# A change to a kernel

A Trainium2 kernel in raw Bass. Each change is traced through the code before it is run; then its result is given, and at the end why.

## The inputs

From the reference program:

~~~python
kernel_name = 'mk_dlrm_tower_d1_rec_r8_2b502e'
~~~

The reference program's inputs, by name, type and shape:

~~~text
r_dense_features: float32 [512, 128]
ids: int32 [512, 26]
tbl_0: float32 [12500, 128]
tbl_1: float32 [12500, 128]
tbl_2: float32 [1000, 128]
tbl_3: float32 [125000, 128]
tbl_4: float32 [1250, 128]
tbl_5: float32 [12500, 128]
tbl_6: float32 [1250, 128]
tbl_7: float32 [12500, 128]
tbl_8: float32 [1250, 128]
tbl_9: float32 [12500, 128]
tbl_10: float32 [1000, 128]
tbl_11: float32 [12500, 128]
tbl_12: float32 [1000, 128]
tbl_13: float32 [1000, 128]
tbl_14: float32 [1250, 128]
tbl_15: float32 [1000, 128]
tbl_16: float32 [1000, 128]
tbl_17: float32 [12500, 128]
tbl_18: float32 [1250, 128]
tbl_19: float32 [12500, 128]
tbl_20: float32 [1250, 128]
tbl_21: float32 [1250, 128]
tbl_22: float32 [1250, 128]
tbl_23: float32 [1250, 128]
tbl_24: float32 [1000, 128]
tbl_25: float32 [1000, 128]
W_top1: float32 [607, 512]
b_top1: float32 [512]
W_top2: float32 [512, 256]
b_top2: float32 [256]
W_top3: float32 [256, 1]
~~~

## The kernel

This version passes the check below.

~~~python
from contextlib import ExitStack
import numpy as np
import concourse.bass as bass
from concourse import mybir
F32 = mybir.dt.float32
F16 = mybir.dt.float16
BF16 = mybir.dt.bfloat16
I32 = mybir.dt.int32
ALU = mybir.AluOpType
ACT = mybir.ActivationFunctionType
P = 128
BATCH = 512
D = 128
TABLES = 26
SLOTS = TABLES + 1
SLOT_PITCH = 32
HID1, HID2 = 512, 256
TILES = BATCH // P
RESIDENT = 6
GATHERED = TABLES - RESIDENT
GROUP = 4
LOAD_GROUPS = [range(f, min(f + GROUP, GATHERED)) for f in range(0, GATHERED, GROUP)]
NG = len(LOAD_GROUPS)
T_BANKS = 5
ROWS_PER_PART = 8
MAX_RESIDENT_ROWS = 2048
LATE = 3
QUADS = 4
MATMULS = P // QUADS
CHUNK = 4
CHUNKS = MATMULS // CHUNK
PROD_BANKS = 5
PROD_W = QUADS * SLOTS
PROD_ROWS = (QUADS - 1) * SLOT_PITCH + SLOTS
HALF = (SLOTS - 1) // 2
ROW_PITCH = 40
K_ROWS = 9
K_PAIRS = K_ROWS * HALF
K_TILES = SLOTS // K_ROWS
AFTER_DENSE, AFTER_PAIRS, AFTER_LAYER1, AFTER_LAYER2 = range(4)
FILL = [[0, 1, 2, 3]] * (TILES - 2) + [[0]]
LOOKUPS = [(r, slice(0, BATCH if r < RESIDENT - LATE else BATCH - P)) for r in range(RESIDENT)]
LOOKUPS += [(r, slice(BATCH - P, BATCH)) for r in range(RESIDENT - LATE, RESIDENT)]
LATE_AFTER = {1: RESIDENT, 2: RESIDENT + 1, 3: RESIDENT + 2}
WARM_UP = 9
B1, B2, W3, ROW_ID = 0, HID1 // P, HID1 // P + HID2 // P, HID1 // P + 2 * (HID2 // P)
N_COLS = ROW_ID + ROWS_PER_PART
def build(nc, dense_t, ids, resident_ids, resident, gathered, w1_pairs, w1_dense, w2, columns, out):
    part_rows = resident[0].shape[0] // ROWS_PER_PART
    assert all(t.shape[0] == part_rows * ROWS_PER_PART <= MAX_RESIDENT_ROWS for t in resident)
    assert part_rows <= P
    with ExitStack() as ctx:
        def sb(name, shape, dt=F32):
            return ctx.enter_context(nc.sbuf_tensor(name, shape, dt))
        def sem(name):
            return ctx.enter_context(nc.semaphore(name))
        ids_sb = sb("ids_sb", [P, TILES, GATHERED], I32)
        emb = sb("emb", [P, 2, GATHERED, D])
        ident = sb("ident", [P, P])
        table = sb("table", [part_rows, RESIDENT, ROWS_PER_PART * D])
        rest = sb("rest", [part_rows, LATE, ROWS_PER_PART * D])
        low = sb("low", [part_rows, LATE, ROWS_PER_PART, D], BF16)
        ids_i = sb("ids_i", [part_rows, RESIDENT, BATCH], I32)
        ids_h = sb("ids_h", [part_rows, 2, BATCH], F16)
        mask = sb("mask", [part_rows, LATE, ROWS_PER_PART, BATCH], BF16)
        known = sb("known", [D, 1 + RESIDENT, BATCH])
        xT = sb("xT", [D, 2, MATMULS, QUADS, SLOT_PITCH])
        inter = sb("inter", [P, SLOTS, MATMULS])
        inter_s = sb("inter_s", [P, SLOTS * (ROW_PITCH + 1) + 1])
        pairs_s = sb("pairs_s", [P, K_TILES, K_PAIRS])
        pairs = sb("pairs", [P, K_TILES, P])
        w1p_sb = sb("w1p_sb", [P, K_TILES, HID1])
        w1d_sb = sb("w1d_sb", [P, 2, HID1])
        w1_sum = sb("w1_sum", [P, HID1])
        w2_sb = sb("w2_sb", [P, HID1 // P, HID2])
        col_sb = sb("col_sb", [P, N_COLS])
        h1 = sb("h1", [P, HID1 // P, P])
        h2 = sb("h2", [P, HID2 // P, P])
        first = sb("first", [1, 2])
        y_row = sb("y_row", [1, BATCH])
        bank = [ctx.enter_context(nc.psum_tensor(f"bank{i}", [P, 512], F32)) for i in range(8)]
        p_bank = bank[2:2 + PROD_BANKS]
        look_bank = [p_bank[0], p_bank[1]]
        t_bank = [p_bank[3], p_bank[4], bank[7], bank[0], bank[1]]
        pt_bank = p_bank[0:K_TILES]
        l1_bank = [bank[0], bank[1]]
        l2_bank = [p_bank[0], p_bank[1]]
        y_bank = p_bank[2]
        s_ids = sem("s_ids")
        s_idb = [sem(f"s_idb{r}") for r in range(RESIDENT)]
        s_table = [sem(f"s_table{r}") for r in range(RESIDENT)]
        s_dense = sem("s_dense")
        s_w1p = sem("s_w1p")
        s_w1d = sem("s_w1d")
        s_w2 = sem("s_w2")
        s_col = sem("s_col")
        s_gather = [[sem(f"s_gather{b}_{g}") for g in range(NG)] for b in range(2)]
        s_first = sem("s_first")
        s_zero = sem("s_zero")
        s_ident = sem("s_ident")
        s_pad = sem("s_pad")
        s_clear = sem("s_clear")
        s_w1sum = sem("s_w1sum")
        s_idh = sem("s_idh")
        s_mask = sem("s_mask")
        s_rest = sem("s_rest")
        s_low = sem("s_low")
        s_look = sem("s_look")
        s_known = sem("s_known")
        s_tr = sem("s_tr")
        s_pack = [sem(f"s_pack{g}") for g in range(NG)]
        s_pack_known = sem("s_pack_known")
        s_prod = sem("s_prod")
        s_take_dve = sem("s_take_dve")
        s_take_act = sem("s_take_act")
        s_blk = sem("s_blk")
        s_wrap = sem("s_wrap")
        s_pick_dve = sem("s_pick_dve")
        s_pick_act = sem("s_pick_act")
        s_ptr = sem("s_ptr")
        s_pair_dve = sem("s_pair_dve")
        s_pair_act = sem("s_pair_act")
        s_l1 = sem("s_l1")
        s_h1_act = sem("s_h1_act")
        s_h1_dve = sem("s_h1_dve")
        s_l2 = sem("s_l2")
        s_h2_act = sem("s_h2_act")
        s_h2_dve = sem("s_h2_dve")
        s_l3 = sem("s_l3")
        s_y = sem("s_y")
        s_out = sem("s_out")
        blocks = inter_s[:, 0:SLOTS * ROW_PITCH].rearrange("s (g f) -> s g f", f=ROW_PITCH)
        def upper_halves(words):
            return words.bitcast(BF16).rearrange("p (k d two) -> p k d two", k=ROWS_PER_PART, two=2)[:, :, :, 1]
        def by_row(words):
            return words.rearrange("p (k d) -> p k d", k=ROWS_PER_PART)
        def partners(k):
            first = (ROW_PITCH + 1) * K_ROWS * k + 1
            rows = inter_s[:, first:first + K_ROWS * (ROW_PITCH + 1)]
            return rows.rearrange("s (g f) -> s g f", g=K_ROWS)[:, :, 0:HALF]
        def picked(k):
            return pairs_s[:, k, :].rearrange("s (g f) -> s g f", g=K_ROWS)
        def slots(t, first, n):
            return xT[:, t % 2, :, :, first:first + n].rearrange("d j q f -> d q j f")
        def pack(t, g):
            n = len(LOAD_GROUPS[g])
            return (slots(t, 1 + RESIDENT + LOAD_GROUPS[g].start, n),
                    t_bank[g % T_BANKS][:, 0:n * P].rearrange("d (f q j) -> d q j f", f=n, q=QUADS))
        def take(c, q):
            rows = slice(32 * q, 32 * q + SLOTS)
            src = p_bank[c % PROD_BANKS][rows, 0:CHUNK * PROD_W].rearrange("p (j n) -> p j n", j=CHUNK)
            src = src[:, :, q * SLOTS:(q + 1) * SLOTS].rearrange("p j g -> p g j")
            return inter[rows, :, CHUNK * c:CHUNK * (c + 1)], src
        block = ctx.enter_context(nc.Block())
        @block.sync
        def _(sp):
            sp.dma_start(ids_sb[:], ids.rearrange("(t s) f -> s t f", s=P)).then_inc(s_ids, 16)
            for r in range(RESIDENT):
                if r >= 1:
                    sp.dma_start(ids_i[:, r, :], resident_ids[r].partition_broadcast(part_rows)).then_inc(s_idb[r], 16)
                sp.dma_start(table[:, r, :], resident[r].rearrange("(p k) d -> p (k d)", k=ROWS_PER_PART)
                             ).then_inc(s_table[r], 16)
            sp.dma_start(known[:, 0, :], dense_t).then_inc(s_dense, 16)
            sp.dma_start(w1d_sb[:], w1_dense.rearrange("(c p) n -> p c n", p=P)).then_inc(s_w1d, 16)
            sp.dma_start(w1p_sb[0:K_PAIRS], w1_pairs.rearrange("(k p) n -> p k n", p=K_PAIRS)).then_inc(s_w1p, 16)
            sp.dma_start(w2_sb[:], w2.rearrange("(c p) n -> p c n", p=P)).then_inc(s_w2, 16)
            sp.wait_ge(s_y, TILES)
            sp.dma_start(out.rearrange("b o -> o b"), y_row[:]).then_inc(s_out, 16)
            sp.wait_ge(s_out, 16)
        @block.gpsimd
        def _(pool):
            nc.gpsimd.memset(ident[:], 0.0).then_inc(s_zero, 1)
            pool.wait_ge(s_zero, 1)
            nc.gpsimd.affine_select(out=ident[:], in_=ident[:], compare_op=ALU.not_equal, fill=1.0, base=0,
                                    pattern=[[-1, P]], channel_multiplier=1).then_inc(s_ident, 1)
            for b in range(2):
                nc.gpsimd.memset(xT[:, b, :, :, SLOTS:SLOT_PITCH], 0.0).then_inc(s_pad, 1)
            pool.wait_ge(s_ids, 16)
            for t in range(TILES):
                for g in range(NG):
                    if t >= 2:
                        pool.wait_ge(s_tr, NG * (t - 2) + g + 1)
                    for f in LOAD_GROUPS[g]:
                        nc.gpsimd.indirect_dma_start(
                            out=emb[:, t % 2, f, :], out_offset=None, in_=gathered[f],
                            in_offset=bass.IndirectOffsetOnAxis(ap=ids_sb[:, t, f:f + 1], axis=0),
                        ).then_inc(s_gather[t % 2][g], 16)
        @block.tensor
        def _(pe):
            def look_up(n):
                r, samples = LOOKUPS[n]
                dst = look_bank[n % 2][:, 0:samples.stop - samples.start]
                if n >= 2:
                    pe.wait_ge(s_known, n - 1)
                pe.wait_ge(s_table[r], 16)
                for part in range(3):
                    if part == 1:
                        pe.wait_ge(s_rest, r + 1)
                    if part == 2:
                        pe.wait_ge(s_low, r + 1)
                    src = [upper_halves(table[:, r, :]), upper_halves(rest[:, r % LATE, :]), low[:, r % LATE]][part]
                    for k in range(ROWS_PER_PART):
                        if part == 0:
                            pe.wait_ge(s_mask, r * ROWS_PER_PART + k + 1)
                        mm = nc.tensor.matmul(dst, src[:, k, :], mask[:, r % LATE, k, samples],
                                              start=(part == 0 and k == 0),
                                              stop=(part == 2 and k == ROWS_PER_PART - 1))
                mm.then_inc(s_look, 1)
            def turn(t, g):
                if t >= 1 and g in (0, 1):
                    pe.wait_ge(s_take_dve, (t - 1) * CHUNKS + g + 4)
                    pe.wait_ge(s_take_act, (t - 1) * CHUNKS + g + 4)
                if t >= 1 and g in (3, 4):
                    pe.wait_ge((s_h1_act, s_h1_dve)[g - 3], t)
                if g >= T_BANKS:
                    pe.wait_ge(s_pack[g - T_BANKS], t + 1)
                pe.wait_ge(s_gather[t % 2][g], (t // 2 + 1) * 16 * len(LOAD_GROUPS[g]))
                for i, f in enumerate(LOAD_GROUPS[g]):
                    mm = nc.tensor.transpose(t_bank[g % T_BANKS][:, i * P:(i + 1) * P],
                                             emb[:, t % 2, f, :], ident[:])
                mm.then_inc(s_tr, 1)
            def fill(t, place):
                if t + 1 < TILES and place < len(FILL[t]):
                    turn(t + 1, FILL[t][place])
            def interact(t):
                pe.wait_ge(s_pad, 2)
                pe.wait_ge(s_pack_known, t + 1)
                for g in range(NG):
                    pe.wait_ge(s_pack[g], t + 1)
                if t >= 1:
                    pe.wait_ge(s_y, t)
                for c in range(CHUNKS):
                    if c >= PROD_BANKS:
                        pe.wait_ge(s_take_dve, t * CHUNKS + c - PROD_BANKS + 1)
                        pe.wait_ge(s_take_act, t * CHUNKS + c - PROD_BANKS + 1)
                    for i in range(CHUNK):
                        x = xT[:, t % 2, c * CHUNK + i, :, :]
                        mm = nc.tensor.matmul(p_bank[c % PROD_BANKS][0:PROD_ROWS, i * PROD_W:(i + 1) * PROD_W],
                                              x.rearrange("d q f -> d (q f)")[:, 0:PROD_ROWS], x[:, :, 0:SLOTS],
                                              start=True, stop=True)
                    mm.then_inc(s_prod, 1)
            def mlp(t):
                pe.wait_ge(s_w1sum, 1)
                pe.wait_ge(s_w1p, 16)
                def layer1(n, weights, x, last):
                    return nc.tensor.matmul(l1_bank[n // 2][:, (n % 2) * P:(n % 2 + 1) * P],
                                            weights[:, n * P:(n + 1) * P], x,
                                            start=(weights is w1_sum and n % 2 == 0), stop=last,
                                            skip_group_check=True)
                for n in range(HID1 // P):
                    layer1(n, w1_sum, known[:, 0, t * P:(t + 1) * P], False)
                fill(t, AFTER_DENSE)
                for k in range(K_TILES):
                    if k == K_TILES - 1:
                        pe.wait_ge(s_pick_dve, t + 1)
                    else:
                        pe.wait_ge(s_pick_act, t * 2 + k + 1)
                    nc.tensor.transpose(pt_bank[k][0:K_PAIRS, 0:P], pairs_s[:, k, :], ident[:]).then_inc(s_ptr, 1)
                    if k == 0:
                        fill(t, AFTER_PAIRS)
                pe.wait_ge(s_pair_act, t * 2 + 1)
                for n in range(HID1 // P):
                    layer1(n, w1p_sb[0:K_PAIRS, 0, :], pairs[0:K_PAIRS, 0, :], False)
                for n in range(HID1 // P):
                    for k in range(1, K_TILES):
                        if n == 0 and k == 1:
                            pe.wait_ge(s_pair_act, t * 2 + 2)
                        elif n == 0:
                            pe.wait_ge(s_pair_dve, t + 1)
                        mm = layer1(n, w1p_sb[0:K_PAIRS, k, :], pairs[0:K_PAIRS, k, :], k == K_TILES - 1)
                    if n % 2:
                        mm.then_inc(s_l1, 1)
                fill(t, AFTER_LAYER1)
                pe.wait_ge(s_w2, 16)
                for half in range(2):
                    pe.wait_ge((s_h1_act, s_h1_dve)[half], t + 1)
                    for m in range(HID2 // P):
                        for c in (2 * half, 2 * half + 1):
                            mm = nc.tensor.matmul(l2_bank[m][:, 0:P], w2_sb[:, c, m * P:(m + 1) * P], h1[:, c, :],
                                                  start=(c == 0), stop=(c == HID1 // P - 1))
                        if half == 1:
                            mm.then_inc(s_l2, 1)
                fill(t, AFTER_LAYER2)
                for m in range(HID2 // P):
                    pe.wait_ge((s_h2_act, s_h2_dve)[m], t + 1)
                    mm = nc.tensor.matmul(y_bank[0:1, 0:P], col_sb[:, W3 + m:W3 + m + 1], h2[:, m, :],
                                          start=(m == 0), stop=(m == HID2 // P - 1))
                mm.then_inc(s_l3, 1)
            pe.wait_ge(s_ident, 1)
            for _ in range(WARM_UP):
                nc.tensor.matmul(look_bank[1][:, 0:P], ident[:], ident[:], start=True, stop=True)
            for r in range(RESIDENT - 1):
                look_up(r)
            for g in range(NG):
                turn(0, g)
            look_up(RESIDENT - 1)
            for t in range(TILES):
                interact(t)
                mlp(t)
                if t + 1 < TILES:
                    for g in range(len(FILL[t]), NG):
                        turn(t + 1, g)
                        if t + 1 == TILES - 1 and g in LATE_AFTER:
                            look_up(LATE_AFTER[g])
        @block.vector
        def _(dve):
            def pack_group(t, g):
                dve.wait_ge(s_tr, t * NG + g + 1)
                if t >= 2:
                    dve.wait_ge(s_prod, (t - 1) * CHUNKS)
                nc.vector.tensor_copy(*pack(t, g)).then_inc(s_pack[g], 1)
            def fill(t, place):
                if t + 1 < TILES and place < len(FILL[t]):
                    pack_group(t + 1, FILL[t][place])
            nc.vector.memset(first[:], 0.0).then_inc(s_first, 1)
            nc.vector.memset(inter[:], 0.0).then_inc(s_clear, 1)
            dve.wait_ge(s_col, 16)
            for r in range(RESIDENT):
                dve.wait_ge(s_idh, r + 1)
                if r >= LATE:
                    dve.wait_ge(s_look, r - LATE + 1)
                for k in range(ROWS_PER_PART):
                    nc.vector.tensor_scalar(mask[:, r % LATE, k, :], ids_h[:, r % 2, :],
                                            col_sb[0:part_rows, ROW_ID + k:ROW_ID + k + 1], None,
                                            ALU.is_equal).then_inc(s_mask, 1)
                dve.wait_ge(s_table[r], 16)
                nc.vector.tensor_tensor(by_row(rest[:, r % LATE, :]), by_row(table[:, r, :]),
                                        upper_halves(table[:, r, :]), ALU.subtract).then_inc(s_rest, 1)
                dve.wait_ge(s_rest, r + 1)
                nc.vector.tensor_tensor(low[:, r % LATE], by_row(rest[:, r % LATE, :]),
                                        upper_halves(rest[:, r % LATE, :]), ALU.subtract).then_inc(s_low, 1)
            for g in range(0, NG, 2):
                pack_group(0, g)
            dve.wait_ge(s_w1d, 16)
            nc.vector.tensor_tensor(w1_sum[:], w1d_sb[:, 0, :], w1d_sb[:, 1, :], ALU.add).then_inc(s_w1sum, 1)
            dve.wait_ge(s_clear, 1)
            for t in range(TILES):
                for c in range(CHUNKS):
                    dve.wait_ge(s_prod, t * CHUNKS + c + 1)
                    for q in (0, 1):
                        last = nc.vector.tensor_copy(*take(c, q))
                    last.then_inc(s_take_dve, 1)
                dve.wait_ge(s_take_dve, (t + 1) * CHUNKS)
                dve.wait_ge(s_take_act, (t + 1) * CHUNKS)
                if t >= 1:
                    dve.wait_ge(s_pick_act, t * 2)
                for rows in (slice(0, K_ROWS), slice(K_ROWS, SLOTS)):
                    nc.vector.transpose(blocks[:, rows, 0:MATMULS], inter[:, rows, :]).then_inc(s_blk, 1)
                dve.wait_ge(s_blk, 2 * t + 2)
                nc.vector.tensor_copy(blocks[:, SLOTS - HALF:SLOTS, SLOTS:SLOTS + HALF],
                                      blocks[:, SLOTS - HALF:SLOTS, 0:HALF]).then_inc(s_wrap, 1)
                dve.wait_ge(s_wrap, t + 1)
                nc.vector.tensor_copy(picked(2), partners(2)).then_inc(s_pick_dve, 1)
                fill(t, AFTER_DENSE)
                dve.wait_ge(s_ptr, t * K_TILES + 3)
                nc.vector.tensor_copy(pairs[0:K_PAIRS, 2, :], pt_bank[2][0:K_PAIRS, 0:P]).then_inc(s_pair_dve, 1)
                dve.wait_ge(s_l1, t * 2 + 2)
                for n in (2, 3):
                    last = nc.vector.tensor_scalar(h1[:, n, :], l1_bank[1][:, (n - 2) * P:(n - 1) * P],
                                                   col_sb[:, B1 + n:B1 + n + 1], 0.0, ALU.add, ALU.max)
                last.then_inc(s_h1_dve, 1)
                fill(t, AFTER_LAYER1)
                dve.wait_ge(s_l2, t * 2 + 2)
                nc.vector.tensor_scalar(h2[:, 1, :], l2_bank[1][:, 0:P], col_sb[:, B2 + 1:B2 + 2], 0.0,
                                        ALU.add, ALU.max).then_inc(s_h2_dve, 1)
                if t + 1 < TILES:
                    for g in range(0, NG, 2):
                        if g not in FILL[t]:
                            pack_group(t + 1, g)
        @block.scalar
        def _(act):
            def pack_group(t, g):
                act.wait_ge(s_tr, t * NG + g + 1)
                if t >= 2:
                    act.wait_ge(s_prod, (t - 1) * CHUNKS)
                nc.scalar.copy(*pack(t, g)).then_inc(s_pack[g], 1)
            def fill(t, place):
                if t + 1 < TILES and place < len(FILL[t]):
                    pack_group(t + 1, FILL[t][place])
            def pack_known(t):
                if t >= 2:
                    act.wait_ge(s_prod, (t - 1) * CHUNKS)
                nc.scalar.copy(slots(t, 0, 1 + RESIDENT),
                               known[:, :, t * P:(t + 1) * P].rearrange("d f (q j) -> d q j f", q=QUADS)
                               ).then_inc(s_pack_known, 1)
            def keep(n):
                r, samples = LOOKUPS[n]
                act.wait_ge(s_look, n + 1)
                nc.scalar.copy(known[:, 1 + r, samples],
                               look_bank[n % 2][:, 0:samples.stop - samples.start]).then_inc(s_known, 1)
            act.dma_start(ids_i[:, 0, :], resident_ids[0].partition_broadcast(part_rows)).then_inc(s_idb[0], 16)
            act.dma_start(col_sb[:], columns).then_inc(s_col, 16)
            act.wait_ge(s_first, 1)
            nc.scalar.activation(first[0:1, 1:2], first[0:1, 0:1], ACT.Relu)
            for r in range(RESIDENT):
                act.wait_ge(s_idb[r], 16)
                if r >= 2:
                    act.wait_ge(s_mask, (r - 1) * ROWS_PER_PART)
                nc.scalar.copy(ids_h[:, r % 2, :], ids_i[:, r, :]).then_inc(s_idh, 1)
                if r >= 2:
                    keep(r - 2)
            keep(RESIDENT - 2)
            for g in range(1, NG, 2):
                pack_group(0, g)
            keep(RESIDENT - 1)
            act.wait_ge(s_known, RESIDENT)
            act.wait_ge(s_dense, 16)
            pack_known(0)
            for t in range(TILES):
                if t == 0:
                    act.wait_ge(s_clear, 1)
                else:
                    act.wait_ge(s_blk, 2 * t)
                for c in range(CHUNKS):
                    act.wait_ge(s_prod, t * CHUNKS + c + 1)
                    for q in (2, 3):
                        last = nc.scalar.copy(*take(c, q))
                    last.then_inc(s_take_act, 1)
                for k in (0, 1):
                    if k == 0:
                        act.wait_ge(s_blk, 2 * t + 1)
                    else:
                        act.wait_ge(s_wrap, t + 1)
                    nc.scalar.copy(picked(k), partners(k)).then_inc(s_pick_act, 1)
                    act.wait_ge(s_ptr, t * K_TILES + k + 1)
                    nc.scalar.copy(pairs[0:K_PAIRS, k, :], pt_bank[k][0:K_PAIRS, 0:P]).then_inc(s_pair_act, 1)
                fill(t, AFTER_PAIRS)
                act.wait_ge(s_l1, t * 2 + 1)
                for n in (0, 1):
                    last = nc.scalar.activation(h1[:, n, :], l1_bank[0][:, n * P:(n + 1) * P], ACT.Relu,
                                                bias=col_sb[:, B1 + n:B1 + n + 1])
                last.then_inc(s_h1_act, 1)
                if t + 2 < TILES:
                    pack_known(t + 1)
                act.wait_ge(s_l2, t * 2 + 1)
                nc.scalar.activation(h2[:, 0, :], l2_bank[0][:, 0:P], ACT.Relu,
                                     bias=col_sb[:, B2:B2 + 1]).then_inc(s_h2_act, 1)
                fill(t, AFTER_LAYER2)
                act.wait_ge(s_l3, t + 1)
                nc.scalar.copy(y_row[0:1, t * P:(t + 1) * P], y_bank[0:1, 0:P]).then_inc(s_y, 1)
                if t + 1 < TILES:
                    for g in range(1, NG, 2):
                        if g not in FILL[t]:
                            pack_group(t + 1, g)
                        if t + 2 == TILES and g == 1:
                            keep(LATE_AFTER[1])
                            keep(LATE_AFTER[2])
                        if t + 2 == TILES and g == 3:
                            keep(LATE_AFTER[3])
                            act.wait_ge(s_known, len(LOOKUPS))
                            pack_known(t + 1)
def kernel(**inputs):
    import concourse.bacc as bacc
    from concourse.bass_utils import run_bass_kernel_spmd
    tables = [np.asarray(inputs[f"tbl_{f}"]) for f in range(TABLES)]
    by_size = sorted(range(TABLES), key=lambda f: tables[f].shape[0])
    small = sorted(by_size[:RESIDENT])
    large = sorted(by_size[RESIDENT:])
    feature = [0] + [f + 1 for f in small + large]
    row_of = {}
    for a in range(SLOTS):
        for b in range(a + 1, SLOTS):
            row_of[a, b] = D + len(row_of)
    order = []
    for g in range(SLOTS):
        for k in range(1, HALF + 1):
            a, b = feature[g], feature[(g + k) % SLOTS]
            order.append(row_of[min(a, b), max(a, b)])
    w1 = np.asarray(inputs["W_top1"])
    last = w1.shape[0] - D
    ids = np.asarray(inputs["ids"])
    columns = [np.asarray(inputs[name]).reshape(-1, P).T for name in ("b_top1", "b_top2", "W_top3")]
    row_id = np.arange(P * ROWS_PER_PART, dtype=np.float32).reshape(P, ROWS_PER_PART)
    arrays = {
        "dense_t": np.asarray(inputs["r_dense_features"]).T,
        "ids": ids[:, large],
        "resident_ids": ids[:, small].T,
        **{f"tbl_{f}": tables[f] for f in range(TABLES)},
        "w1_pairs": w1[order],
        "w1_dense": np.concatenate([w1[:D], w1[last:]]),
        "w2": inputs["W_top2"],
        "columns": np.concatenate(columns + [row_id], axis=1),
    }
    nc = bacc.Bacc("TRN2", target_bir_lowering=False, num_devices=1)
    sent, aps = {}, {}
    for name, a in arrays.items():
        a = np.ascontiguousarray(a)
        sent[f"in_{name}"] = a
        aps[name] = nc.dram_tensor(f"in_{name}", a.shape, mybir.dt.from_np(a.dtype), kind="ExternalInput").ap()
    out = nc.dram_tensor("out_y", (BATCH, 1), F32, kind="ExternalOutput").ap()
    build(nc, aps["dense_t"], aps["ids"], aps["resident_ids"], [aps[f"tbl_{f}"] for f in small],
          [aps[f"tbl_{f}"] for f in large], aps["w1_pairs"], aps["w1_dense"], aps["w2"], aps["columns"], out)
    r = run_bass_kernel_spmd(nc, [sent], core_ids=[0])
    return r.results[0]["out_y"]
~~~

## The check

Each version is built for the chip and then run in the instruction-level simulator with its race detector on. The run must end, and the outputs must be finite and agree with the reference within bounds. A version can fail by a data race, a semaphore race, a deadlock, NaN or inf, wrong values, a read of memory that it has not written, or a refusal by the build. The simulator fills memory that was never written with NaN and refuses most reads of bytes that still belong to an earlier tile.

## Change 1, to the kernel above

~~~diff
--- before.py
+++ after.py
@@ -21,10 +21,9 @@
 GROUP = 4
 LOAD_GROUPS = [range(f, min(f + GROUP, GATHERED)) for f in range(0, GATHERED, GROUP)]
 NG = len(LOAD_GROUPS)
-T_BANKS = 5
 ROWS_PER_PART = 8
 MAX_RESIDENT_ROWS = 2048
-LATE = 3
+KEPT = 3
 QUADS = 4
 MATMULS = P // QUADS
 CHUNK = 4
@@ -38,10 +37,12 @@
 K_PAIRS = K_ROWS * HALF
 K_TILES = SLOTS // K_ROWS
 AFTER_DENSE, AFTER_PAIRS, AFTER_LAYER1, AFTER_LAYER2 = range(4)
-FILL = [[0, 1, 2, 3]] * (TILES - 2) + [[0]]
-LOOKUPS = [(r, slice(0, BATCH if r < RESIDENT - LATE else BATCH - P)) for r in range(RESIDENT)]
-LOOKUPS += [(r, slice(BATCH - P, BATCH)) for r in range(RESIDENT - LATE, RESIDENT)]
-LATE_AFTER = {1: RESIDENT, 2: RESIDENT + 1, 3: RESIDENT + 2}
+FILL = [[[0], [1], [2], [3, 4]]] * (TILES - 2) + [[[0], [1], [2], []]]
+LOOKUPS = [(0, 0, 4, 0), (1, 0, 4, 1), (2, 0, 4, 0), (3, 0, 3, 1), (4, 0, 3, 0), (5, 0, 2, 1),
+           (5, 2, 3, 1), (3, 3, 4, 1), (4, 3, 4, 0), (5, 3, 4, 1)]
+EARLY_GROUPS = {2: [0, 1, 2, 3], 3: [4]}
+AT_END = {0: 6, 1: 7}
+BEFORE_GROUP = {3: 8, 4: 9}
 WARM_UP = 9
 B1, B2, W3, ROW_ID = 0, HID1 // P, HID1 // P + HID2 // P, HID1 // P + 2 * (HID2 // P)
 N_COLS = ROW_ID + ROWS_PER_PART
@@ -58,11 +59,11 @@
         emb = sb("emb", [P, 2, GATHERED, D])
         ident = sb("ident", [P, P])
         table = sb("table", [part_rows, RESIDENT, ROWS_PER_PART * D])
-        rest = sb("rest", [part_rows, LATE, ROWS_PER_PART * D])
-        low = sb("low", [part_rows, LATE, ROWS_PER_PART, D], BF16)
+        rest = sb("rest", [part_rows, KEPT, ROWS_PER_PART * D])
+        low = sb("low", [part_rows, KEPT, ROWS_PER_PART, D], BF16)
         ids_i = sb("ids_i", [part_rows, RESIDENT, BATCH], I32)
         ids_h = sb("ids_h", [part_rows, 2, BATCH], F16)
-        mask = sb("mask", [part_rows, LATE, ROWS_PER_PART, BATCH], BF16)
+        mask = sb("mask", [part_rows, KEPT, ROWS_PER_PART, BATCH], BF16)
         known = sb("known", [D, 1 + RESIDENT, BATCH])
         xT = sb("xT", [D, 2, MATMULS, QUADS, SLOT_PITCH])
         inter = sb("inter", [P, SLOTS, MATMULS])
@@ -80,7 +81,6 @@
         y_row = sb("y_row", [1, BATCH])
         bank = [ctx.enter_context(nc.psum_tensor(f"bank{i}", [P, 512], F32)) for i in range(8)]
         p_bank = bank[2:2 + PROD_BANKS]
-        look_bank = [p_bank[0], p_bank[1]]
         t_bank = [p_bank[3], p_bank[4], bank[7], bank[0], bank[1]]
         pt_bank = p_bank[0:K_TILES]
         l1_bank = [bank[0], bank[1]]
@@ -109,6 +109,7 @@
         s_known = sem("s_known")
         s_tr = sem("s_tr")
         s_pack = [sem(f"s_pack{g}") for g in range(NG)]
+        s_pack_end = sem("s_pack_end")
         s_pack_known = sem("s_pack_known")
         s_prod = sem("s_prod")
         s_take_dve = sem("s_take_dve")
@@ -142,10 +143,16 @@
             return pairs_s[:, k, :].rearrange("s (g f) -> s g f", g=K_ROWS)
         def slots(t, first, n):
             return xT[:, t % 2, :, :, first:first + n].rearrange("d j q f -> d q j f")
-        def pack(t, g):
+        def pack(t, g, half=None):
             n = len(LOAD_GROUPS[g])
-            return (slots(t, 1 + RESIDENT + LOAD_GROUPS[g].start, n),
-                    t_bank[g % T_BANKS][:, 0:n * P].rearrange("d (f q j) -> d q j f", f=n, q=QUADS))
+            js = slice(0, MATMULS) if half is None else slice(half * MATMULS // 2, (half + 1) * MATMULS // 2)
+            return (slots(t, 1 + RESIDENT + LOAD_GROUPS[g].start, n)[:, :, js, :],
+                    t_bank[g][:, 0:n * P].rearrange("d (f q j) -> d q j f", f=n, q=QUADS)[:, :, js, :])
+        def look_dst(n):
+            _, first, end, b = LOOKUPS[n]
+            return p_bank[b][:, 0:(end - first) * P]
+        def lookups_before(t):
+            return RESIDENT + sum(t > u for u in AT_END) + (len(BEFORE_GROUP) if t == TILES - 1 else 0)
         def take(c, q):
             rows = slice(32 * q, 32 * q + SLOTS)
             src = p_bank[c % PROD_BANKS][rows, 0:CHUNK * PROD_W].rearrange("p (j n) -> p j n", j=CHUNK)
@@ -188,21 +195,22 @@
         @block.tensor
         def _(pe):
             def look_up(n):
-                r, samples = LOOKUPS[n]
-                dst = look_bank[n % 2][:, 0:samples.stop - samples.start]
-                if n >= 2:
-                    pe.wait_ge(s_known, n - 1)
+                r, first, end, b = LOOKUPS[n]
+                samples = slice(first * P, end * P)
+                before = [m for m in range(n) if LOOKUPS[m][3] == b]
+                if before:
+                    pe.wait_ge(s_known, before[-1] + 1)
                 pe.wait_ge(s_table[r], 16)
                 for part in range(3):
                     if part == 1:
                         pe.wait_ge(s_rest, r + 1)
                     if part == 2:
                         pe.wait_ge(s_low, r + 1)
-                    src = [upper_halves(table[:, r, :]), upper_halves(rest[:, r % LATE, :]), low[:, r % LATE]][part]
+                    src = [upper_halves(table[:, r, :]), upper_halves(rest[:, r % KEPT, :]), low[:, r % KEPT]][part]
                     for k in range(ROWS_PER_PART):
                         if part == 0:
                             pe.wait_ge(s_mask, r * ROWS_PER_PART + k + 1)
-                        mm = nc.tensor.matmul(dst, src[:, k, :], mask[:, r % LATE, k, samples],
+                        mm = nc.tensor.matmul(look_dst(n), src[:, k, :], mask[:, r % KEPT, k, samples],
                                               start=(part == 0 and k == 0),
                                               stop=(part == 2 and k == ROWS_PER_PART - 1))
                 mm.then_inc(s_look, 1)
@@ -212,24 +220,26 @@
                     pe.wait_ge(s_take_act, (t - 1) * CHUNKS + g + 4)
                 if t >= 1 and g in (3, 4):
                     pe.wait_ge((s_h1_act, s_h1_dve)[g - 3], t)
-                if g >= T_BANKS:
-                    pe.wait_ge(s_pack[g - T_BANKS], t + 1)
                 pe.wait_ge(s_gather[t % 2][g], (t // 2 + 1) * 16 * len(LOAD_GROUPS[g]))
                 for i, f in enumerate(LOAD_GROUPS[g]):
-                    mm = nc.tensor.transpose(t_bank[g % T_BANKS][:, i * P:(i + 1) * P],
+                    mm = nc.tensor.transpose(t_bank[g][:, i * P:(i + 1) * P],
                                              emb[:, t % 2, f, :], ident[:])
                 mm.then_inc(s_tr, 1)
             def fill(t, place):
-                if t + 1 < TILES and place < len(FILL[t]):
-                    turn(t + 1, FILL[t][place])
+                for g in FILL[t][place] if t + 1 < TILES else ():
+                    turn(t + 1, g)
             def interact(t):
                 pe.wait_ge(s_pad, 2)
-                pe.wait_ge(s_pack_known, t + 1)
+                pe.wait_ge(s_pack_known, t + 2)
                 for g in range(NG):
                     pe.wait_ge(s_pack[g], t + 1)
-                if t >= 1:
-                    pe.wait_ge(s_y, t)
                 for c in range(CHUNKS):
+                    if c == CHUNKS // 2:
+                        pe.wait_ge(s_pack_end, t + 1)
+                    if c == 1:
+                        pe.wait_ge(s_known, lookups_before(t))
+                    if c == 2 and t >= 1:
+                        pe.wait_ge(s_y, t)
                     if c >= PROD_BANKS:
                         pe.wait_ge(s_take_dve, t * CHUNKS + c - PROD_BANKS + 1)
                         pe.wait_ge(s_take_act, t * CHUNKS + c - PROD_BANKS + 1)
@@ -288,49 +298,48 @@
                 mm.then_inc(s_l3, 1)
             pe.wait_ge(s_ident, 1)
             for _ in range(WARM_UP):
-                nc.tensor.matmul(look_bank[1][:, 0:P], ident[:], ident[:], start=True, stop=True)
-            for r in range(RESIDENT - 1):
+                nc.tensor.matmul(p_bank[1][:, 0:P], ident[:], ident[:], start=True, stop=True)
+            for r in range(RESIDENT):
                 look_up(r)
-            for g in range(NG):
-                turn(0, g)
-            look_up(RESIDENT - 1)
+                for g in EARLY_GROUPS.get(r, ()):
+                    turn(0, g)
             for t in range(TILES):
                 interact(t)
                 mlp(t)
-                if t + 1 < TILES:
-                    for g in range(len(FILL[t]), NG):
+                if t + 2 == TILES:
+                    for g in range(3, NG):
+                        look_up(BEFORE_GROUP[g])
                         turn(t + 1, g)
-                        if t + 1 == TILES - 1 and g in LATE_AFTER:
-                            look_up(LATE_AFTER[g])
+                elif t + 1 < TILES:
+                    look_up(AT_END[t])
         @block.vector
         def _(dve):
             def pack_group(t, g):
                 dve.wait_ge(s_tr, t * NG + g + 1)
                 if t >= 2:
                     dve.wait_ge(s_prod, (t - 1) * CHUNKS)
-                nc.vector.tensor_copy(*pack(t, g)).then_inc(s_pack[g], 1)
+                nc.vector.tensor_copy(*pack(t, g, 0 if g == NG - 1 else None)).then_inc(s_pack[g], 1)
             def fill(t, place):
-                if t + 1 < TILES and place < len(FILL[t]):
-                    pack_group(t + 1, FILL[t][place])
+                for g in FILL[t][place] if t + 1 < TILES else ():
+                    if g % 2 == 0:
+                        pack_group(t + 1, g)
             nc.vector.memset(first[:], 0.0).then_inc(s_first, 1)
             nc.vector.memset(inter[:], 0.0).then_inc(s_clear, 1)
             dve.wait_ge(s_col, 16)
             for r in range(RESIDENT):
                 dve.wait_ge(s_idh, r + 1)
-                if r >= LATE:
-                    dve.wait_ge(s_look, r - LATE + 1)
+                if r >= KEPT:
+                    dve.wait_ge(s_look, r - KEPT + 1)
                 for k in range(ROWS_PER_PART):
-                    nc.vector.tensor_scalar(mask[:, r % LATE, k, :], ids_h[:, r % 2, :],
+                    nc.vector.tensor_scalar(mask[:, r % KEPT, k, :], ids_h[:, r % 2, :],
                                             col_sb[0:part_rows, ROW_ID + k:ROW_ID + k + 1], None,
                                             ALU.is_equal).then_inc(s_mask, 1)
                 dve.wait_ge(s_table[r], 16)
-                nc.vector.tensor_tensor(by_row(rest[:, r % LATE, :]), by_row(table[:, r, :]),
+                nc.vector.tensor_tensor(by_row(rest[:, r % KEPT, :]), by_row(table[:, r, :]),
                                         upper_halves(table[:, r, :]), ALU.subtract).then_inc(s_rest, 1)
                 dve.wait_ge(s_rest, r + 1)
-                nc.vector.tensor_tensor(low[:, r % LATE], by_row(rest[:, r % LATE, :]),
-                                        upper_halves(rest[:, r % LATE, :]), ALU.subtract).then_inc(s_low, 1)
-            for g in range(0, NG, 2):
-                pack_group(0, g)
+                nc.vector.tensor_tensor(low[:, r % KEPT], by_row(rest[:, r % KEPT, :]),
+                                        upper_halves(rest[:, r % KEPT, :]), ALU.subtract).then_inc(s_low, 1)
             dve.wait_ge(s_w1d, 16)
             nc.vector.tensor_tensor(w1_sum[:], w1d_sb[:, 0, :], w1d_sb[:, 1, :], ALU.add).then_inc(s_w1sum, 1)
             dve.wait_ge(s_clear, 1)
@@ -363,31 +372,34 @@
                 dve.wait_ge(s_l2, t * 2 + 2)
                 nc.vector.tensor_scalar(h2[:, 1, :], l2_bank[1][:, 0:P], col_sb[:, B2 + 1:B2 + 2], 0.0,
                                         ALU.add, ALU.max).then_inc(s_h2_dve, 1)
-                if t + 1 < TILES:
-                    for g in range(0, NG, 2):
-                        if g not in FILL[t]:
-                            pack_group(t + 1, g)
+                fill(t, AFTER_LAYER2)
+                if t + 2 == TILES:
+                    pack_group(t + 1, NG - 1)
         @block.scalar
         def _(act):
             def pack_group(t, g):
                 act.wait_ge(s_tr, t * NG + g + 1)
                 if t >= 2:
                     act.wait_ge(s_prod, (t - 1) * CHUNKS)
-                nc.scalar.copy(*pack(t, g)).then_inc(s_pack[g], 1)
+                if g == NG - 1:
+                    nc.scalar.copy(*pack(t, g, 1)).then_inc(s_pack_end, 1)
+                else:
+                    nc.scalar.copy(*pack(t, g)).then_inc(s_pack[g], 1)
             def fill(t, place):
-                if t + 1 < TILES and place < len(FILL[t]):
-                    pack_group(t + 1, FILL[t][place])
-            def pack_known(t):
+                for g in FILL[t][place] if t + 1 < TILES else ():
+                    if g % 2 == 1 or g == NG - 1:
+                        pack_group(t + 1, g)
+            def pack_known(t, n):
+                act.wait_ge(s_known, RESIDENT - 1 if t == 0 else lookups_before(t))
                 if t >= 2:
                     act.wait_ge(s_prod, (t - 1) * CHUNKS)
-                nc.scalar.copy(slots(t, 0, 1 + RESIDENT),
-                               known[:, :, t * P:(t + 1) * P].rearrange("d f (q j) -> d q j f", q=QUADS)
+                nc.scalar.copy(slots(t, 0, n),
+                               known[:, 0:n, t * P:(t + 1) * P].rearrange("d f (q j) -> d q j f", q=QUADS)
                                ).then_inc(s_pack_known, 1)
             def keep(n):
-                r, samples = LOOKUPS[n]
+                r, first, end, _ = LOOKUPS[n]
                 act.wait_ge(s_look, n + 1)
-                nc.scalar.copy(known[:, 1 + r, samples],
-                               look_bank[n % 2][:, 0:samples.stop - samples.start]).then_inc(s_known, 1)
+                nc.scalar.copy(known[:, 1 + r, first * P:end * P], look_dst(n)).then_inc(s_known, 1)
             act.dma_start(ids_i[:, 0, :], resident_ids[0].partition_broadcast(part_rows)).then_inc(s_idb[0], 16)
             act.dma_start(col_sb[:], columns).then_inc(s_col, 16)
             act.wait_ge(s_first, 1)
@@ -397,15 +409,21 @@
                 if r >= 2:
                     act.wait_ge(s_mask, (r - 1) * ROWS_PER_PART)
                 nc.scalar.copy(ids_h[:, r % 2, :], ids_i[:, r, :]).then_inc(s_idh, 1)
-                if r >= 2:
+                if 2 <= r < RESIDENT - 1:
                     keep(r - 2)
-            keep(RESIDENT - 2)
-            for g in range(1, NG, 2):
-                pack_group(0, g)
+            for r in range(RESIDENT - 3, RESIDENT - 1):
+                for g in EARLY_GROUPS.get(r - 1, ()):
+                    act.wait_ge(s_tr, g + 1)
+                    nc.scalar.copy(*pack(0, g, 0 if g == NG - 1 else None)).then_inc(s_pack[g], 1)
+                    if g == NG - 1:
+                        nc.scalar.copy(*pack(0, g, 1)).then_inc(s_pack_end, 1)
+                keep(r)
+            act.wait_ge(s_dense, 16)
+            pack_known(0, RESIDENT)
+            act.wait_ge(s_look, RESIDENT)
+            nc.scalar.copy(slots(0, RESIDENT, 1), look_dst(RESIDENT - 1)[:, 0:P].rearrange(
+                "d (f q j) -> d q j f", f=1, q=QUADS)).then_inc(s_pack_known, 1)
             keep(RESIDENT - 1)
-            act.wait_ge(s_known, RESIDENT)
-            act.wait_ge(s_dense, 16)
-            pack_known(0)
             for t in range(TILES):
                 if t == 0:
                     act.wait_ge(s_clear, 1)
@@ -431,24 +449,21 @@
                                                 bias=col_sb[:, B1 + n:B1 + n + 1])
                 last.then_inc(s_h1_act, 1)
                 if t + 2 < TILES:
-                    pack_known(t + 1)
+                    pack_known(t + 1, 1 + RESIDENT)
                 act.wait_ge(s_l2, t * 2 + 1)
                 nc.scalar.activation(h2[:, 0, :], l2_bank[0][:, 0:P], ACT.Relu,
                                      bias=col_sb[:, B2:B2 + 1]).then_inc(s_h2_act, 1)
                 fill(t, AFTER_LAYER2)
                 act.wait_ge(s_l3, t + 1)
                 nc.scalar.copy(y_row[0:1, t * P:(t + 1) * P], y_bank[0:1, 0:P]).then_inc(s_y, 1)
-                if t + 1 < TILES:
-                    for g in range(1, NG, 2):
-                        if g not in FILL[t]:
-                            pack_group(t + 1, g)
-                        if t + 2 == TILES and g == 1:
-                            keep(LATE_AFTER[1])
-                            keep(LATE_AFTER[2])
-                        if t + 2 == TILES and g == 3:
-                            keep(LATE_AFTER[3])
-                            act.wait_ge(s_known, len(LOOKUPS))
-                            pack_known(t + 1)
+                if t + 2 == TILES:
+                    keep(BEFORE_GROUP[3])
+                    pack_group(t + 1, 3)
+                    keep(BEFORE_GROUP[4])
+                    pack_known(t + 1, 1 + RESIDENT)
+                    pack_group(t + 1, 4)
+                elif t + 1 < TILES:
+                    keep(AT_END[t])
 def kernel(**inputs):
     import concourse.bacc as bacc
     from concourse.bass_utils import run_bass_kernel_spmd
~~~

### Trace

1. The diff, hunk by hunk.
- Constants: `T_BANKS` goes, `LATE` becomes `KEPT`. `FILL` becomes lists of groups. `LOOKUPS` becomes `(r, first, end, bank)`, ten entries. `EARLY_GROUPS`, `AT_END = {0: 6, 1: 7}` and `BEFORE_GROUP` are new.
- Buffers: `rest`, `low`, `mask` keep three slots; `look_bank` is replaced by `p_bank[b]`; semaphore `s_pack_end` is new.
- Helpers: `pack` gains `half`; `look_dst` and `lookups_before` are new.
- PE: `look_up` waits per bank; `fill` runs a list; `interact` waits `s_pack_known` at `t + 2`, `s_known` at chunk 1, `s_y` at chunk 2 and `s_pack_end` at chunk 4; start and tail are reordered.
- DVE: tile 0 packs go; `pack_group` of group 4 takes half 0; the tail changes.
- ACT: it packs all groups of tile 0; `pack_known(t, n)` gains a wait on `s_known`; slot 6 of tile 0 comes straight from PSUM; late `keep` calls move.

2. Lookup coverage and banks. Residents 0 to 2 cover tiles 0-3. Residents 3 and 4 cover 0-2, then 3. Resident 5 covers 0-1, then 2, then 3. `r % KEPT` gives slots 0, 1, 2 for residents 3, 4, 5, and no later resident overwrites those. Bank waits by `before[-1] + 1`: n=2 wants 1, n=3 wants 2, n=4 wants 3, n=5 wants 4, n=6 wants 6, n=7 wants 7, n=8 wants 5, n=9 wants 8. Each names the keep of the previous user of that bank, so the count is sound for reuse among lookups.

3. Does the start deadlock? PE runs lookups 0, 1, 2, turns 0-3, lookup 3, turn 4, lookups 4 and 5. ACT keeps 0, 1, 2 inside its id loop, packs groups 0-3, runs `keep(3)`, packs group 4, runs `keep(4)`. Lookup 3 needs `s_known` 2, lookup 4 needs 3, and lookup 5 needs 4, which `keep(3)` gives. DVE masks for r=5 need `s_look` 3. ACT's id copy for r=5 needs `s_mask` 32, the masks through r=3, which need `s_look` 1. Nothing loops.

4. Tile 0's known features. `pack_known(0, RESIDENT)` waits `s_known` for `RESIDENT - 1` = 5 and copies slots 0-5. The next copy reads `look_dst(5)[:, 0:P]` after `s_look` 6 and fills slot 6. Two increments give `s_pack_known` 2, matching `t + 2` at t=0. `keep(RESIDENT - 1)` then makes `s_known` 6. PE chunk 0 writes `p_bank[0]`, whose reader `keep(4)` finished before the first `pack_known` increment. Chunk 1 waits `lookups_before(0)` = 6 before writing `p_bank[1]`. Closed.

5. Halves of group 4. `js` is 0-15 or 16-31. Chunks 0-3 use j below 16; chunk 4 starts at j=16 after `pe.wait_ge(s_pack_end, t + 1)`. The views keep the same four dims with a shorter j, and slot 6's view has f=1. ACT reads PSUM and writes SBUF, which is legal.

6. Semaphore `s_pack`. For tile 0 ACT increments every entry, and later DVE increments the even ones. Can DVE's increment meet PE's wait for 1? DVE's pack of (1, 0) waits on `s_tr` 6, from a turn PE issues after passing `interact(0)`. The increments are ordered.

7. Tile 0 in the main loop, ACT side, counting `s_known`. Only `keep` increments it. Before the loop the keeps are 0, 1, 2, then 3, 4, then 5: value 6. Within iteration t=0 ACT takes its chunks, picks pairs, runs `fill(t, AFTER_PAIRS)`, computes `h1`, then reaches `if t + 2 < TILES: pack_known(t + 1, 1 + RESIDENT)`, that is `pack_known(1, 7)`. Its first line is `act.wait_ge(s_known, RESIDENT - 1 if t == 0 else lookups_before(t))`. What is `lookups_before(1)`? The sum `t > u for u in AT_END` runs over keys 0 and 1: `1 > 0` counts, `1 > 1` does not. The last term is 0, as 1 is not 3. The result is 6 + 1 = 7.

8. Who raises `s_known` from 6 to 7? The seventh increment is `keep(6)`. Its only call for t=0 is `keep(AT_END[t])` at the end of the same ACT iteration, after `h2`, the fill and the `y_row` copy. ACT issues its own program in order, and the Trainium skill (PSUM page) describes its queue as strict FIFO. The wait therefore sits in front of the only instruction that could satisfy it. Could another engine help? No other line has `.then_inc(s_known, 1)`.

9. The rest of the machine confirms the stall. PE in `mlp(0)` passes layer 1 and, since `h1` was incremented before the wait, does layer 2 plus the AFTER_LAYER2 turns. It then stops at `pe.wait_ge((s_h2_act, s_h2_dve)[0], 1)`, because ACT's `h2[:, 0, :]` follows the blocked wait. `look_up(6)` follows `mlp(0)`, so `s_look` never reaches 7 either. DVE runs on to tile 1 and waits for `s_prod` 9. SP waits for `s_y` 4. No schedule escapes. The target of 7 fits `interact(1)`, which runs after `look_up(6)`, but not `pack_known(1)`.

10. Remaining places. DVE's half 0 and ACT's half 1 of group 4 both read `bank[1]` over all partitions with no order between them; the skill's PSUM page warns that read against read on one bank and quadrant collides. For tile 1, ACT's half comes after the blocked wait, so the overlap is never reached. Chunk 2's `s_y` wait covers `y_bank` = `p_bank[2]`. Turns 3 and 4 wait on `s_h1_act` and `s_h1_dve` before rewriting banks 0 and 1. The tail `pack_known(3)` wants 6 + 2 + 2 = 10 after `keep(9)`, which is consistent, but it is not reached.

11. Ranking. The first fault met is ACT's wait for `s_known` 7 in tile 0, certain on every schedule. The bank 1 read overlap is only possible, and lies behind it. Everything traced before that wait is ordered. The forecast is a hang, with ACT waiting on its own later `keep(6)`.

Verdict before the run: it deadlocks (chance of passing: 2 in 100).

### Result

The version deadlocked.

~~~text
DeadlockException: Deadlock detected!
simulate(): machine quiescent with 31 timeline(s) still parked — deadlock:
  core 0 I-1313: parked on SemWait { wait: SyncWait { sync_type: semaphore, id: 148, ant_name: Some("s_prod"), wait_mode: sem_ge_imm, wait_value: Some(9), wait_reg: None }, receive_overhead_ns: 7 }
  core 0 I-1539: parked on SemWait { wait: SyncWait { sync_type: semaphore, id: 139, ant_name: Some("s_known"), wait_mode: sem_ge_imm, wait_value: Some(7), wait_reg: None }, receive_overhead_ns: 8 }
[cut]
~~~

## Trying a fix

Steps 7 to 9 found it: the `s_known` wait of 7 is ACT's in `pack_known(1, 7)`; `s_prod` 9 is DVE's. The list is cut. `pack_known(2, 7)` repeats the slip, wanting 8 before `keep(7)`. The repair must count covering lookups only: 6, 7, then 10.

~~~diff
--- before.py
+++ after.py
@@ -391,5 +391,5 @@
                         pack_group(t + 1, g)
             def pack_known(t, n):
-                act.wait_ge(s_known, RESIDENT - 1 if t == 0 else lookups_before(t))
+                act.wait_ge(s_known, RESIDENT - 1 + t if t + 1 < TILES else lookups_before(t))
                 if t >= 2:
                     act.wait_ge(s_prod, (t - 1) * CHUNKS)
~~~

The waits become 5, 6, 7 and 10. Lookup 5 covers tile 1, lookup 6 covers tile 2, and each keep precedes its wait on ACT. PE's chunk 1 targets still guard bank reuse. The remaining risk is step 10: DVE and ACT now reach their shared reads of `bank[1]`, unordered, in tiles 1 to 3. These reads touch disjoint columns and change no data, so a pass is likelier if the check accepts them. Chance of passing: 83 in 100.

The patched version failed with a data race.

~~~text
PsumBankConflict: PSUM bank conflict (core 0): Activation READ(bank1) and the earlier DVE READ(bank1) both use PSUM bank 1, partitions 0-31, and nothing orders them: the earlier instruction is DVE instruction #90 and engine Activation is only synchronized with DVE instructions through #87. Two engines may not access one 2048-byte PSUM bank within the same 32-partition quadrant at the same time, reads included and whether or not their bytes overlap (here partitions 0-127 on DVE and 0-127 on Activation): the bank is one single-ported RAM per partition and the hardware does not arbitrate. On trn2 the NEFF runs to completion and NRT reports TRAINIUM_NC_ERROR_TYPE_PSUM_COLLISION (NRT_EXEC_COMPLETED_WITH_ERR, code 1004), a colliding read can return corrupted data and a colliding Activation or DVE write is mostly dropped; measured for every pairing of a PE write, an Activation read or write and a DVE read or write in one block, clean across quadrants and across banks. Order the two with a semaphore wait, or put them on different banks. (neuron-cc's scheduler fences such pairs, in a pass con
~~~

### A second try, on top of the first

The first fault is gone: ACT now passes `pack_known`, and the collision that step 10 named, hidden behind the stall, shows. The message, cut at its end, reports reads of bank 1 by DVE instruction #90 and Activation, synchronized only through #87. Likely these are the two group 4 copies of tile 1. Both `pack_group(1, 4)` calls wait for `s_tr` 10 and then read `t_bank[4]`, which is `bank[1]`, on all partitions. The change split one copy into halves and left them unordered. Disjoint columns do not help, since the bank is the unit. DVE increments `s_pack[4]` after half 0, so ACT can wait for `t + 1` before half 1. Chunks 0 to 3 need only half 0, hence DVE goes first. Tile 0's halves both run on ACT.

~~~diff
--- before.py
+++ after.py
@@ -383,4 +383,5 @@
                     act.wait_ge(s_prod, (t - 1) * CHUNKS)
                 if g == NG - 1:
+                    act.wait_ge(s_pack[g], t + 1)
                     nc.scalar.copy(*pack(t, g, 1)).then_inc(s_pack_end, 1)
                 else:
~~~

ACT made `s_pack[4]` 1 in tile 0, and DVE adds one per later tile, so targets 2, 3 and 4 are met by half 0 of the same tile. DVE reaches it after its own `h2`, without needing anything that ACT does after the new wait, so no cycle forms. PE reuses `bank[1]` only after `s_pack_end`. A further hidden bank conflict remains possible, but the other reuses trace as ordered. Chance of passing: 88 in 100.

The patched version passed the check.

The pass confirms that the two waits together clear the reported stall and collision; the patched version was not run on a chip. It cures both: group 4 stays split, but ACT's half no longer overlaps DVE's. Counting DVE's compute instructions from 1, #90 is the half 0 copy of tile 1 and #87 is the second `h1` write, whose `s_h1_dve` `turn(1, 4)` waits for, so the message does name the group 4 copies. The first try's "change no data" is false for a chip, where colliding reads can return corrupted data. `RESIDENT - 1 + t` must be recounted by hand if `LOOKUPS` changes.

## Why change 1 failed

By the code's order and the PSUM page's strict FIFO for ScalarE, ACT cannot pass a wait whose increment it issues later; a chip would hang too. Before the change, ACT's waits on `s_known` followed the `keep` calls that reach the target. The second rule, from the same page, is that two engines' reads of one bank and quadrant need an order; DVE alone had packed group 4.

The trace in hindsight. The forecast was right. Steps 7 and 8 decided it, and step 9's stall picture agrees with the message. The second fault, named in step 10, was reached once the first was mended: the check refused it because nothing orders the two reads.

To carry over. When a change adds a semaphore wait to an in-order engine's program, count, for each loop trip, the increments that can come before the wait is passed, which are that engine's own earlier ones and those of other engines that need nothing behind the wait, and compare the target; a count made for another engine's position may be too high. When it splits a PSUM read between two engines, order the halves if they share a bank and a 32-partition quadrant, whatever their columns.
